# A change to a kernel

A Trainium2 kernel in raw Bass. Each change is traced through the code before it is run; then its result is given, and at the end why.

## The inputs

From the reference program:

~~~python
kernel_name = 'mk_conv_seq_d4_conv_nchw16_r4_045031'
~~~

The reference program's inputs, by name, type and shape:

~~~text
x: float32 [16, 16, 32, 32]
L0_conv_pn_g: float32 [1024]
L0_conv_pn_b: float32 [1024]
L0_conv_Wqk_p: float32 [1024, 2048]
L0_conv_Wv_p: float32 [1024, 1024]
L0_conv_conv_p_w: float32 [128, 1, 3, 3]
L0_conv_conv_p_b: float32 [128]
L0_conv_Wout_p: float32 [1024, 1024]
L0_conv_pln_g: float32 [1024]
L0_conv_pln_b: float32 [1024]
L0_conv_Wqk_w: float32 [1024, 2048]
L0_conv_wn_g: float32 [16384]
L0_conv_wn_b: float32 [16384]
L0_conv_Wv_w: float32 [16384, 1024]
L0_conv_conv_w_w: float32 [128, 1, 3, 3]
L0_conv_conv_w_b: float32 [128]
L0_conv_Wout_w: float32 [1024, 16384]
L1_conv_w1: float32 [16, 16, 3, 3]
L1_conv_b1: float32 [16]
L1_conv_w2: float32 [16, 16, 3, 3]
L1_conv_b2: float32 [16]
L2_conv_w1: float32 [16, 16, 3, 3]
L2_conv_b1: float32 [16]
L2_conv_w2: float32 [16, 16, 3, 3]
L2_conv_b2: float32 [16]
L3_conv_alpha_param: float32 []
L3_conv_beta_param: float32 []
~~~

## The kernel

This version passes the check below. Parts that the changes do not touch are left out, as marked.

~~~python
from contextlib import ExitStack
import concourse.bass as bass
from concourse import mybir
F32 = mybir.dt.float32
ALU = mybir.AluOpType
ACT = mybir.ActivationFunctionType
AX = mybir.AxisListType
P = 128
B, C, S = 16, 16, 32
HEADS = 8
PS = 8
PPW = S // PS
TOK = B * PPW * PPW
PD = PS * PS * C
WD = S * S * C
DH = PD // HEADS
KC = PD // P
TT = TOK // P
NBLK = TT * HEADS
BL = B // TT
G = 4
RG = S // G
WP = S + 2
ROWF = WP * B
ROW = S * B
NSLOT = 4
SLOTF = KC * 1024
HALFF = SLOTF // 2
QUARTERF = SLOTF // 4
PREFIX = ["q", "V0", "V1", "V2", "V3", "V4", "k", "V5", "V6", "V7", "v", "wq", "V8", "V9", "wk", "V10", "o",
          "V11", "V12", "V13", "V14", "V15"]
AFTER_Q = NSLOT + PREFIX.index("q")
NV = WD // P // KC
NO = WD // 1024
STEPS = 10
NCH = 4
CC = C // NCH
EARLY = 24
SLOTS = STEPS * NCH
LN_EPS, D_EPS, DT = 1e-5, 1e-6, 0.01
LN2 = 0.6931471805599453
NCONV = 4
WS = 2
EDGES = (0, 6, 12, 18, 24, 28, 32)
SLOTS_OF = tuple(e // WS for e in EDGES[1:])
WAVES = len(SLOTS_OF)
NPIECE = 4
QUAD = 32
def columns(w, layer):
    return (0 if w == 0 else EDGES[w] - 1 - layer), (S if w == WAVES - 1 else EDGES[w + 1] - 1 - layer)
CONV_INSIDE = {3: (0, 0), 4: (0, 1), 5: (0, 2), 6: (1, 0), 7: (1, 1), 8: (1, 2), 9: (2, 0), 10: (2, 1), 11: (2, 2),
               12: (3, 0), 13: (3, 2), 14: (4, 1), 15: (4, 3)}
CONV_AHEAD = {14: (4, 0)}
CONV_AFTER = {5: [(0, 3)], 8: [(1, 3)], 11: [(2, 3)], 12: [(3, 1)], 13: [(3, 3)], 14: [(4, 2)],
              15: [(5, layer) for layer in range(NCONV)]}
CONV_ORDER = [c for s_ in range(NO) for c in [d[s_] for d in (CONV_AHEAD, CONV_INSIDE) if s_ in d] + CONV_AFTER.get(s_, [])]
assert CONV_ORDER == [(w, layer) for w in range(WAVES) for layer in range(NCONV)]
def halo_rows(eng, copy, shifts, w, layer, source, waits, halo_sem):
    a_, b_ = columns(w, layer)
    src, halo = source
    at = slice(a_ * B, b_ * B)
    cols = lambda part, g0, g1, dw: src[part, g0:g1, a_ + dw:b_ + dw, :].rearrange("p g w b -> p g (w b)")
    for semaphore, count in waits:
        eng.wait_ge(semaphore, count)
    for dw in shifts:
        copy(halo[dw * QUAD:(dw + 1) * QUAD, 1:G, at], cols(slice(P - QUAD, P), 0, G - 1, dw)).then_inc(halo_sem, 1)
    for n, dw in enumerate(shifts):
        eng.wait_ge(halo_sem, (w * NCONV + layer) * 2 * len(shifts) + n + 1)
        copy(halo[dw * QUAD:dw * QUAD + C, 0:G - 1, at], cols(slice(0, C), 1, G, dw)).then_inc(halo_sem, 1)
def parts(x):
    return [(2, S)] if x < NCH - 1 else [(2, S // 2 + 1), (S // 2 + 1, S)]
def early_columns(half):
    return (EARLY, S) if half else (0, EARLY)
def conv_done(w, layer):
    return w * NCONV // 2 + layer // 2 + 1
PARAMS = [("pn_g", KC), ("pn_b", KC), ("pln_g", KC), ("pln_b", KC), ("wn_g", P), ("wn_b", P),
# ... lines 77 to 81 left out
    _at += _w
NPARAM = _at
UX = ((1, "SV"), (-1, "-SV"))
UY = ((0, "2DV"), (1, "DV"), (-1, "DV"))
UXY = ((2, "DS"), (1, "2DS"), (-1, "-2DS"), (-2, "-DS"))
UYY = ((0, "6DD"), (1, "4DD"), (-1, "4DD"), (2, "DD"), (-2, "DD"))
UXX = ((0, "-2SS"), (2, "SS"), (-2, "SS"))
MATS = ["SV", "-SV", "DV", "2DV", "SS", "-2SS", "DS", "2DS", "-2DS", "-DS", "DD", "4DD", "6DD"]
NF = (S - 2) * B
EDGE_BANK = (3, 4, 0, 1)
REST_BANK = (7, 7, 6, 5)
TURN0_BANK = {1: 0, 2: 2, 3: 4}
X3_AT = (2, 1, 3, 4)
MIXED, OUTER, STEP = 2, 3, 7
ONE, MINUS_TWO, ALPHA, BETA = range(2 * len(MATS), 2 * len(MATS) + 4)
NVM = (BETA + 1) * S
TURNS = NCH - 1
SEL = 2 * S - RG
class Slot:
    def __init__(self, k):
        self.k, self.q, self.live = k, k % 2, 1 <= k <= SLOTS
        self.i, self.c = (k - 1) // NCH, (k - 1) % NCH
        self.first = self.i == 0
def build(nc, x_patch, x_window, x_conv, params, wqk_p, wv_p, wout_p, wqk_w, wv_w, wout_w,
          conv_band, conv_halo, vmats, edge, select, image, out):
    with ExitStack() as ctx:
        def sb(name, cols):
            return ctx.enter_context(nc.sbuf_tensor(name, [P, cols], F32))
        def sem(name):
            return ctx.enter_context(nc.semaphore(name))
# ... lines 112 to 124 left out
        bank = ctx.enter_context(nc.psum_tensor("bank", [P, 8, 512], F32))
        def par(name):
            a, b = COL[name]
            return prm[:, a:b]
# ... lines 129 to 131 left out
        def quarter(k, n):
            return ring[:, (4 * (k % NSLOT) + n) * QUARTERF:(4 * (k % NSLOT) + n + 1) * QUARTERF].rearrange("p (k n) -> p k n", k=KC)
# ... lines 134 to 147 left out
        at = [0]
        def sm(cols):
            at[0] += cols
            return small[:, at[0] - cols:at[0]]
# ... lines 152 to 162 left out
        ld_patch, ld_prm, ld_win, ld_img = sem("ld_patch"), sem("ld_prm"), sem("ld_win"), sem("ld_img")
        ld_half = [sem(f"ld_half{r}") for r in range(2 * NSLOT)]
        ld_band, ld_vm, ld_edge, ld_sel = sem("ld_band"), sem("ld_vm"), sem("ld_edge"), sem("ld_sel")
        pe = {n: sem("pe_" + n) for n in (
            "slot_used", "patch_mean", "patch_var", "win_mean", "pool", "win_var", "pl_mean", "pl_var", "qkv",
            "scores", "vt", "pt", "attn", "out", "ds", "conv", "fld1", "fld2", "fldxy", "step", "hn", "edge", "chunk", "turn0")}
        ve = {n: sem("ve_" + n) for n in (
            "order", "consts", "patch_centred", "fl", "pool_sums", "win_sums", "win_centred", "win_sq_sums", "xw", "pl_sums",
            "pl_sq_sums", "pln", "negmax", "prob", "pf", "dsl", "stage", "conv", "bank_turn", "img",
            "clip1", "clipxy", "clip2", "slope", "outer", "khk", "khh", "u", "pad", "scales", "mats", "fin", "halo", "u_in", "band", "turn0")}
        ac = {n: sem("ac_" + n) for n in (
            "order", "patch_sq", "patch_std", "fl", "win_sq", "win_std", "pl_std", "qkv", "vt", "exp", "pt", "rows",
            "wwk", "wv", "conv", "p2", "sqr", "sqxy", "lnw", "psq", "w15", "ln", "invk", "invh", "low", "high", "x3",
            "halo", "u_in", "turn0")}
        po = {n: sem("po_" + n) for n in ("zero", "bandz", "padz", "cxy", "m", "num", "cross", "clip_k", "clip_h", "turnz")}
        st_image, ld_u = sem("st_image"), [sem(f"ld_u{c}") for c in range(NCH)]
        ld_turn = [[sem(f"ld_turn{t}_{c}") for c in range(NCH)] for t in range(1, NCH)]
        ld_last, st_out = [sem(f"ld_last{n}") for n in range(NPIECE)], sem("st_out")
        block = ctx.enter_context(nc.Block())
        CB = (RG + 2) * C
        bands = reg_c[:, 0:3 * NCONV * CB].rearrange("p (m n) -> p m n", n=CB)
        hmats = xw[:, 0:2 * NCONV * P].rearrange("p (m n) -> p m n", n=P)
        NB, NH = 3 * NCONV * 3 * C, NCONV * C
# ... lines 186 to 188 left out
        def halo_source(layer):
            return (xa4, halo_of[0]) if layer % 2 == 0 else (xb4, halo_of[1])
        def halo_waits(w, layer):
            if layer == 0:
                return [(ve["stage"], SLOTS_OF[w]), (po["zero"], 4)]
            before = ve if layer % 2 == 0 else ac
            return [(before["conv"], conv_done(w, layer - 1))]
        la = [0]
        def arena(cols):
            la[0] += cols
            return ring[:, la[0] - cols:la[0]]
        u = [reg_a[:, x * ROWF:(x + 1) * ROWF] for x in range(3)] + [reg_g[:, 0:ROWF]]
        u3 = lambda c: u[c].rearrange("p (w b) -> p w b", b=B)
        x3 = arena(NCH * ROW).rearrange("p (x n) -> p x n", x=NCH)
        edge_m = arena(P)
        dual = lambda cols: [arena(cols) for _ in range(2)]
        vm, sel = arena(NVM), arena(C * SEL)
        turned = arena(TURNS * NCH * ROWF).rearrange("p (t c n) -> p t c n", t=TURNS, c=NCH)
        u_in = lambda c: u[c][:, B:(S + 1) * B]
        u_half = lambda c, half: u[c][:, B + early_columns(half)[0] * B:B + early_columns(half)[1] * B]
        f01, f34, mix = dual(2 * NF), dual(2 * NF), dual(NF)
        p2, cxy, cross, mxy, sqm, num, slope, lnw = (dual(NF) for _ in range(8))
        ab, den, inv_h, kh = dual(2 * NF), dual(2 * NF), dual(NF), dual(2 * NF)
        clip_k, clip_h, low = dual(NF), dual(NF), dual(NF)
        assert la[0] <= NSLOT * SLOTF
        def bank_set(q):
            return 5 - 5 * q
        def rest_done(x):
            return {1: (ac["u_in"], 1), 3: (ac["u_in"], 2), 2: (ve["u_in"], 1), 0: (ve["u_in"], 2)}[x]
        def pair(q):
            return bank[:, bank_set(q):bank_set(q) + 2, 0:NF]
        def mat(n, quad):
            return vm[quad * QUAD:(quad + 1) * QUAD, n * S:(n + 1) * S]
        def half_ready(eng, k, h):
            eng.wait_ge(ld_half[2 * (k % NSLOT) + h], 16 * (k // NSLOT + 1 + (h == 1 and k % NSLOT == AFTER_Q % NSLOT and k >= AFTER_Q)))
        k1 = len(PREFIX)
        thin_kinds = [kind for kind in PREFIX if kind[0] in "Vw"]
        U_W = 2 * (max(thin_kinds.index("wq"), thin_kinds.index("wk")) + 1)
        U_V = 2 * len(thin_kinds)
        U_ALL = U_V + 2 * NO
        def released(k, h):
            kind = PREFIX[k] if k < k1 else None
            if kind in ("q", "k", "v"):
                return pe["qkv"], 4 * ("q", "k", "v").index(kind) + 2 * (h + 1)
            if kind == "o":
                return pe["out"], 2 * (h + 1)
            return pe["slot_used"], 2 * (thin_kinds.index(kind) if kind else len(thin_kinds) + k - k1) + h + 1
        @block.sync
        def _(sp):
# ... lines 238 to 272 left out
            sp.wait_ge(pe["slot_used"], U_ALL)
            sp.dma_start(vm[:, 0:ALPHA * S], vmats).then_inc(ld_vm, 16)
            sp.dma_start(sel, select).then_inc(ld_sel, 16)
            sp.dma_start(edge_m, edge).then_inc(ld_edge, 16)
            sp.wait_ge(po["padz"], 2)
            sp.wait_ge(ve["conv"], conv_done(WAVES - 2, NCONV - 1))
            to = image.rearrange("(c g r) n -> c g r n", c=C, g=G)
            for r in range(RG):
                sp.dma_start(to[:, :, r, :], xa4[r * C:(r + 1) * C, :, 1:1 + EARLY, :]).then_inc(st_image, 16)
            sp.wait_ge(st_image, 16 * RG)
            def early(x):
                sp.dma_start(u_half(x, 0), image[x * P:(x + 1) * P, :]).then_inc(ld_u[x], 16)
# ... lines 285 to 292 left out
            def turn(c):
                for t in range(1, NCH):
                    cut_ = QUAD * t
                    sp.dma_start(turned[cut_:P, t - 1, c, :], u[c][0:P - cut_, :]).then_inc(ld_turn[t - 1][c], 16)
                    sp.dma_start(turned[0:cut_, t - 1, c, :], u[c][P - cut_:P, :]).then_inc(ld_turn[t - 1][c], 16)
# ... lines 298 to 312 left out
        def _(te):
            def all_sum(dst, src, ready, value, signal):
                te.wait_ge(ready, value)
                te.matmul(dst, ones[:, :], src, start=True, stop=True).then_inc(pe[signal], 1)
# ... lines 317 to 347 left out
            def v_slot(s):
                k = PREFIX.index(f"V{s}")
                thin(k, lambda c: xw[:, (s * KC + c) * B:(s * KC + c) * B + 2 * B], 7, 0, s == 0, False)
            def keep_busy(times):
                for _ in range(times):
                    te.matmul(bank[:, 6, :], ones[:, :], prm[:, 0:512], start=True, stop=True)
# ... lines 354 to 369 left out
            def w_slot(kind):
                te.wait_ge(ve["pln"], 1)
                thin(PREFIX.index(kind), lambda c: pln[:, c * 2 * B:(c + 1) * 2 * B], 6, 256 * ("wq", "wk").index(kind), True, True)
# ... lines 373 to 441 left out
            te.matmul(bank[:, 3, 0:64], reg_b[:, 0:P], ident.rearrange("p (g b) -> p g b", g=G)[:, :, 0:B],
                      start=True, stop=True).then_inc(pe["ds"], 1)
            for n in range(11, NV):
                v_slot(n)
            def conv(w, layer):
# ... lines 447 to 460 left out
                for dw in range(3):
                    te.matmul(out_(0, G), bands[:, layer * 3 + dw, C:C + P], src[:, :, a_ + dw:b_ + dw, :],
                              start=(dw == 0), stop=False, skip_group_check=True)
                te.wait_ge(ac["halo"], 2 * (w * NCONV + layer + 1))
                te.wait_ge(ve["halo"], 4 * (w * NCONV + layer + 1))
                te.matmul(out_(0, G - 1), hmats[0:6 * C, layer, :], halo[0:6 * C, 0:G - 1, a_ * B:b_ * B],
                          start=False, stop=True, skip_group_check=True)
                te.matmul(out_(G - 1, G), hmats[0:6 * C, layer + NCONV, :], halo[0:6 * C, G - 1, a_ * B:b_ * B],
                          start=False, stop=True, skip_group_check=True).then_inc(pe["conv"], 1)
            for s_ in range(NO):
                i, m = s_ // NSLOT, s_ % NSLOT
                te.wait_ge(ve["bank_turn"], s_ + 1)
                if s_ == SLOTS_OF[0]:
                    te.wait_ge(ve["band"], 2 * G + 3)
                if s_ in CONV_AHEAD:
                    conv(*CONV_AHEAD[s_])
# ... lines 477 to 481 left out
            te.wait_ge(ve["conv"], conv_done(WAVES - 1, NCONV - 1))
            def chunk_rest(x, to, t):
                for g in range(G):
                    for j in range(CC):
                        from_ = (x * CC + j) * SEL + (G - 1 - g) * RG
                        at_ = slice(QUAD * ((j + t) % NCH), QUAD * ((j + t) % NCH + 1))
                        ins = te.matmul(bank[at_, to, 0:(S - EARLY) * B], sel[:, from_:from_ + S],
                                        xa4[:, g, 1 + EARLY:1 + S, :], start=(g == 0), stop=(g == G - 1), skip_group_check=True)
                return ins
            chunk_rest(1, REST_BANK[1], 0).then_inc(pe["chunk"], 1)
            for t in (2, 1, 3):
                chunk_rest(0, TURN0_BANK[t], t).then_inc(pe["turn0"], 1)
            def stencil(field, a, t, terms, n):
                off, m = terms[n]
                m = MATS.index(m) + (0 if a.first else len(MATS))
                whole = (u[a.c] if t == 0 else turned[:, t - 1, a.c, :]).rearrange("p (w b) -> p w b", b=B)
                for j in range(NCH):
                    at_ = slice(QUAD * ((j + t) % NCH), QUAD * ((j + t) % NCH + 1))
                    last = te.matmul(bank[QUAD * j:QUAD * (j + 1), field, 0:NF], mat(m, (j + t) % NCH), whole[at_, 2 + off:S + off, :],
                                     start=(n == 0), stop=(n == len(terms) - 1), skip_group_check=True)
                return last
            def add(to, m, from_, start, stop):
                for j in range(NCH):
                    at_ = slice(QUAD * j, QUAD * (j + 1))
                    last = te.matmul(bank[at_, to, 0:NF], mat(m, j), from_[at_, :], start=start, stop=stop, skip_group_check=True)
                return last
            def slot_step(k):
                now, old, older = Slot(k), Slot(k - 1), Slot(k - 2)
                if old.live:
                    te.wait_ge(ld_turn[2][old.c], 32 * (old.i + 1))
                    if old.k == 1:
                        te.wait_ge(ve["turn0"], 2)
                    if old.k > 1:
                        te.wait_ge(ve["clip2"], old.k - 1)
                    stencil(OUTER + 1, old, 3, UYY, 0)
                    stencil(MIXED, old, 2, UXY, 2)
                    if old.k > 1:
                        te.wait_ge(ve["clip2"], old.k - 1)
                    stencil(OUTER, old, 1, UXX, 0)
                    stencil(MIXED, old, 2, UXY, 3).then_inc(pe["fldxy"], 1)
                if older.live:
                    te.wait_ge(ve["outer"], older.k)
                    add(bank_set(older.q) + 1, ONE, ab[older.q][:, 0:NF], True, False)
                if old.live:
# ... lines 526 to 531 left out
                if older.live:
                    te.wait_ge(po["cross"], older.k)
                    add(bank_set(older.q) + 1, MINUS_TWO, cross[older.q], False, True).then_inc(pe["hn"], 1)
                if old.live:
                    stencil(OUTER + 1, old, 3, UYY, 3)
                if now.live:
                    te.wait_ge(ld_turn[1][now.c], 32 * (now.i + 1))
                    if now.k == 1:
                        te.wait_ge(ve["turn0"], 1)
                    if now.k > 1:
                        te.wait_ge(ve["clipxy"], now.k - 1)
                    stencil(MIXED, now, 2, UXY, 0)
                if old.live:
# ... lines 545 to 551 left out
                if now.live:
                    stencil(MIXED, now, 2, UXY, 1)
                    te.wait_ge(ld_turn[0][now.c], 32 * (now.i + 1))
                    if now.k == 1:
                        te.wait_ge(ac["turn0"], 1)
                    if now.k > 2:
                        te.wait_ge(ve["khk"], now.k - 2)
                    if now.k == 2:
                        te.wait_ge(*rest_done(3))
                    stencil(bank_set(now.q), now, 1, UY, 0)
                if older.live:
                    te.wait_ge(po["clip_k"], older.k)
                    if older.k > 1:
                        te.wait_ge(ve["u"], older.k - 1)
                    add(STEP, ALPHA, clip_k[older.q], True, False)
                if now.live:
                    if now.k > 2:
                        te.wait_ge(ve["khh"], now.k - 2)
                    elif now.k == 2:
                        te.wait_ge(*rest_done(2))
                    stencil(bank_set(now.q) + 1, now, 2, UX, 0)
                    stencil(bank_set(now.q), now, 1, UY, 1)
                if older.live:
                    te.wait_ge(po["clip_h"], older.k)
                    add(STEP, BETA, clip_h[older.q], False, True).then_inc(pe["step"], 1)
                if now.live:
                    stencil(bank_set(now.q) + 1, now, 2, UX, 1)
                    stencil(bank_set(now.q), now, 1, UY, 2).then_inc(pe["fld1"], 1)
            te.wait_ge(ld_vm, 16)
            te.wait_ge(ve["mats"], 2)
            for k in range(1, SLOTS + 2):
                slot_step(k)
            te.wait_ge(ld_edge, 16)
            for x in range(NCH):
                if x == NCH - 1:
                    slot_step(SLOTS + 2)
                if x < 2:
                    te.wait_ge(ve["clip2"], SLOTS)
                else:
                    te.wait_ge(ve["khk"], SLOTS - 1)
                    te.wait_ge(ve["khh"], SLOTS - 1)
                te.wait_ge(ve["u"], SLOTS - NCH + x + 1)
                for n, (a_, b_) in enumerate(parts(x)):
                    te.matmul(bank[:, EDGE_BANK[x] + n, 0:(b_ - a_) * B], edge_m, u[x][:, a_ * B:b_ * B],
                              start=True, stop=True).then_inc(pe["edge"], 1)
        @block.vector
        def _(v):
            n_order = [0]
            def then(ins):
                n_order[0] += 1
                ins.then_inc(ve["order"], 1)
                v.wait_ge(ve["order"], n_order[0])
            def kb(row, k):
                return row.unsqueeze(1).to_broadcast([P, k, row.shape[1]])
# ... lines 606 to 660 left out
            for n in range(4):
# ... lines 662 to 664 left out
                then(v.scalar_tensor_tensor(prob[:, 4 * n:4 * n + 4, :],
                                            bank[:, n, :].rearrange("p (i k) -> p i k", k=P), DH ** -0.5,
                                            kb(par("mask"), 4), ALU.mult, ALU.add))
            v.tensor_reduce(negmax, prob, AX.X, ALU.max, negate=True).then_inc(ve["negmax"], 1)
            v.wait_ge(ac["vt"], 4)
            then(v.tensor_scalar(reg_g[:, :], reg_f[:, :], par("cp_w")[:, 4:5], par("cp_b"), ALU.mult, ALU.add))
# ... lines 671 to 725 left out
            then(v.tensor_scalar(reg_b[:, 0:64], ones[:, 0:64], ds[:, 0:1], None, ALU.mult))
            v.tensor_scalar(reg_b[:, 64:128], ones[:, 0:64], ds[:, 1:2], None, ALU.mult).then_inc(ve["dsl"], 1)
            v.wait_ge(pe["ds"], 1)
            for t in range(TT):
# ... lines 730 to 744 left out
            for n in range(2):
                taps = band_of[n].rearrange("p (m n) -> p m n", n=3 * C)
                for j in range(G):
                    q0, r = j * QUAD, 2 * j + n
                    o = bands[q0:q0 + QUAD, :, r * C:(r + 3) * C]
                    if n:
                        v.wait_ge(ve["band"], j + 1)
                        v.tensor_tensor(o, o, taps[q0:q0 + QUAD], ALU.add).then_inc(ve["band"], 1)
                    else:
                        v.tensor_copy(o, taps[q0:q0 + QUAD]).then_inc(ve["band"], 1)
            v.wait_ge(ac["wv"], 1)
            wv_s, w0, t1, t2 = (reg_b[:, 256 * n:256 * n + 256] for n in range(4))
# ... lines 757 to 767 left out
            for o, which in ((hmats[0:6 * C, 0:NCONV, P - C:P], "even"), (hmats[0:6 * C, 0:NCONV, 0:C], "odd"),
                             (hmats[0:6 * C, NCONV:, 0:C], "odd")):
                v.tensor_scalar(o, halo_in, par(which)[0:6 * C], None, ALU.mult).then_inc(ve["band"], 1)
            def conv(w, layer):
                a_, b_ = columns(w, layer)
                v.wait_ge(pe["conv"], w * NCONV + layer + 1)
                xv = xa4[:, :, 1 + a_:1 + b_, :]
                v.scalar_tensor_tensor(
                    xv, bank[:, layer % 2, 0:G * (b_ - a_) * B].rearrange("p (g w b) -> p g w b", g=G, b=B),
                    par("conv_b")[:, layer:layer + 1], xv, ALU.add, ALU.add).then_inc(ve["conv"], 1)
            for n in ("alpha", "beta"):
                then(v.scalar_tensor_tensor(par(n), par(n), -1.0, par(n), ALU.mult, ALU.max))
            v.tensor_scalar(dt_ab, prm[:, COL["alpha"][0]:COL["beta"][1]], DT, None, ALU.mult).then_inc(ve["scales"], 1)
            def halo_and_conv(w, layer):
                halo_rows(v, v.tensor_copy, (1, 2), w, layer, halo_source(layer), halo_waits(w, layer), ve["halo"])
                if layer % 2:
                    conv(w, layer)
            for s_ in range(NO):
# ... lines 786 to 792 left out
                v.wait_ge(ve["bank_turn"], s_ + NSLOT + 1)
                xv = xa4[:, :, 1 + WS * s_:1 + WS * (s_ + 1), :]
                got = tr.rearrange("p (g w b) -> p g w b", g=G, b=2 * B)[:, :, :, 0:B]
                v.tensor_tensor(xv, xv, got, ALU.add).then_inc(ve["stage"], 1)
                for w, layer in CONV_AFTER.get(s_, ()):
                    halo_and_conv(w, layer)
            def rest_in(x):
                v.wait_ge(pe["chunk"], {2: 2, 0: 4}[x])
                v.tensor_copy(u_half(x, 1), bank[:, REST_BANK[x], 0:(S - EARLY) * B]).then_inc(ve["u_in"], 1)
            def slot_step(k):
                now, old, older = Slot(k), Slot(k - 1), Slot(k - 2)
                two = lambda a_: a_.rearrange("p (x n) -> p x n", x=2)
                if old.live:
                    v.wait_ge(ac["p2"], old.k)
                    v.wait_ge(ac["sqr"], old.k)
                    v.scalar_tensor_tensor(slope[old.q], pair(old.q)[:, 1, :], 1.0, p2[old.q], ALU.add, ALU.add).then_inc(ve["slope"], 1)
                    v.wait_ge(pe["fld2"], old.k)
                    v.tensor_scalar(two(f34[old.q]), bank[:, OUTER:OUTER + 2, 0:NF], 10.0, -10.0, ALU.min, ALU.max).then_inc(ve["clip2"], 1)
                    v.wait_ge(ve["clip2"], old.k)
                    v.scalar_tensor_tensor(two(ab[old.q]), pair(old.q), 1.0, two(f34[old.q]), ALU.add, ALU.mult).then_inc(ve["outer"], 1)
                    if old.k == 1:
                        rest_in(0)
                if now.live:
                    v.wait_ge(pe["fld1"], now.k)
                    v.tensor_scalar(two(f01[now.q]), pair(now.q), 10.0, -10.0, ALU.min, ALU.max).then_inc(ve["clip1"], 1)
                    v.wait_ge(pe["fldxy"], now.k)
                    v.tensor_scalar(mix[now.q], bank[:, MIXED, 0:NF], 10.0, -10.0, ALU.min, ALU.max).then_inc(ve["clipxy"], 1)
                    if now.k == 1:
                        rest_in(2)
                if older.live:
                    v.wait_ge(ac["high"], older.k)
                    if older.first:
                        v.wait_ge(ac["x3"], X3_AT[older.c])
                    inner = u[older.c][:, 2 * B:S * B]
                    v.scalar_tensor_tensor(inner, bank[:, STEP, 0:NF], DT, inner, ALU.subtract, ALU.add).then_inc(ve["u"], 1)
                if old.live:
                    v.wait_ge(po["num"], old.k)
                    v.wait_ge(ac["invk"], old.k)
                    v.tensor_tensor(kh[old.q][:, 0:NF], num[old.q], pair(old.q)[:, 0, :], ALU.mult).then_inc(ve["khk"], 1)
                if older.live:
                    if older.k <= SLOTS - NCH:
                        v.wait_ge(ve["u"], older.k)
                        image_ = u3(older.c)
                        v.tensor_copy(image_[:, 1:S + 1:S - 1, :], image_[:, 2:S:S - 3, :]).then_inc(ve["pad"], 1)
                if old.live:
                    v.wait_ge(pe["hn"], old.k)
                    v.wait_ge(ac["invh"], old.k)
                    v.tensor_tensor(kh[old.q][:, NF:2 * NF], pair(old.q)[:, 1, :], inv_h[old.q], ALU.mult).then_inc(ve["khh"], 1)
            v.wait_ge(ld_vm, 16)
            for n, m in enumerate((ALPHA, BETA)):
                v.tensor_scalar(vm[:, m * S:(m + 1) * S], vm[:, ONE * S:(ONE + 1) * S], dt_ab[:, n:n + 1], None, ALU.mult).then_inc(ve["mats"], 1)
            for n, t in enumerate((2, 3)):
                v.wait_ge(pe["turn0"], 2 * n + 1)
                v.tensor_copy(turned[:, t - 1, 0, B + EARLY * B:B + S * B], bank[:, TURN0_BANK[t], 0:(S - EARLY) * B]).then_inc(ve["turn0"], 1)
            v.wait_ge(po["padz"], 2)
            v.wait_ge(ve["scales"], 1)
            def finish(x):
                v.wait_ge(ac["x3"], NCH)
                x3c = x3[:, x, :].rearrange("p (w b) -> p w b", b=B)
                for n, (a_, b_) in enumerate(parts(x)):
                    v.wait_ge(pe["edge"], x + n + 1)
                    got = bank[:, EDGE_BANK[x] + n, 0:(b_ - a_) * B].rearrange("p (w b) -> p w b", b=B)
                    inner = x3c[:, a_ - 1:b_ - 1, :]
                    v.scalar_tensor_tensor(inner, got, 0.7, inner, ALU.mult, ALU.add).then_inc(ve["fin"], 1)
                    w0, w1 = (0 if a_ == 2 else S - 1), (S if b_ == S else 1)
                    step, from_ = max(w1 - w0 - 1, 1), (b_ - a_ - 1 if a_ > 2 else 0)
                    rim = x3c[:, w0:w1:step, :]
                    v.scalar_tensor_tensor(rim, got[:, from_::max(b_ - a_ - 1, 1), :] if w1 - w0 > 1 else got[:, from_:from_ + 1, :], 0.7,
                                           rim, ALU.mult, ALU.add).then_inc(ve["fin"], 1)
            for k in range(1, SLOTS + 2):
                slot_step(k)
            for x in range(NCH - 1):
                finish(x)
            slot_step(SLOTS + 2)
            finish(NCH - 1)
        @block.scalar
        def _(a):
            a.dma_start(prm[:, :], params).then_inc(ld_prm, 16)
            nc.scalar.preload_act_table_set("sqrt_and_others")
            a.wait_ge(ve["consts"], 1)
            for h in range(2):
                at_h = slice(h * KC * TOK // 2, (h + 1) * KC * TOK // 2)
                a.wait_ge(ve["patch_centred"], h + 1)
                a.activation(reg_b[:, at_h], reg_a[:, at_h], ACT.Square).then_inc(ac["patch_sq"], 1)
            a.wait_ge(pe["patch_var"], 1)
            a.activation(rstd_p, bank[:, 1, 0:TOK], ACT.Sqrt, bias=eps_ln, scale=1.0 / PD).then_inc(ac["patch_std"], 1)
            a.wait_ge(ld_prm, 16)
            for c in range(KC):
                a.wait_ge(ve["fl"], c + 1)
                a.activation(fl[:, c, :], fl[:, c, :], ACT.Identity, bias=par("pn_b")[:, c:c + 1]).then_inc(ac["fl"], 1)
            a.wait_ge(ve["win_centred"], 1)
            a.activation(reg_g[:, :], xw[:, 0:P * B], ACT.Square).then_inc(ac["win_sq"], 1)
            for n in range(4):
                if n == 1:
                    a.wait_ge(pe["pl_var"], 1)
                    a.activation(pl_rstd, bank[:, 1, 0:B], ACT.Sqrt, bias=eps_ln, scale=1.0 / PD).then_inc(ac["pl_std"], 1)
                if n == 2:
                    a.wait_ge(pe["win_var"], 1)
                    a.activation(wrstd, bank[:, 2, 0:B], ACT.Sqrt, bias=eps_ln, scale=1.0 / WD).then_inc(ac["win_std"], 1)
                a.wait_ge(pe["qkv"], n + 1)
                a.activation(reg_c[:, n * 512:(n + 1) * 512], bank[:, 4 + n % 2, :], ACT.Copy).then_inc(ac["qkv"], 1)
# ... lines 894 to 925 left out
            for w, layer in CONV_ORDER:
                a_, b_ = columns(w, layer)
                halo_rows(a, lambda o, i: a.activation(o, i, ACT.Copy), (0,), w, layer, halo_source(layer),
                          halo_waits(w, layer), ac["halo"])
                if layer % 2:
                    continue
                a.wait_ge(pe["conv"], w * NCONV + layer + 1)
                a.activation(xb4[:, :, 1 + a_:1 + b_, :],
                             bank[:, layer % 2, 0:G * (b_ - a_) * B].rearrange("p (g w b) -> p g w b", g=G, b=B),
                             ACT.Relu, bias=par("conv_b")[:, layer:layer + 1]).then_inc(ac["conv"], 1)
            def rest_in(x):
                a.wait_ge(pe["chunk"], {1: 1, 3: 3}[x])
                a.activation(u_half(x, 1), bank[:, REST_BANK[x], 0:(S - EARLY) * B], ACT.Copy).then_inc(ac["u_in"], 1)
            def share(x):
                a.wait_ge(ld_u[x], 16)
                a.wait_ge(*rest_done(x))
                a.activation(x3[:, x, :], u_in(x), ACT.Copy, scale=0.3).then_inc(ac["x3"], 1)
            def slot_step(k):
                now, old, older = Slot(k), Slot(k - 1), Slot(k - 2)
                if old.live:
                    a.wait_ge(ve["clip1"], old.k)
                    a.activation(pair(old.q), f01[old.q].rearrange("p (x n) -> p x n", x=2), ACT.Square).then_inc(ac["sqr"], 1)
                    if old.k == 1:
                        rest_in(3)
                    a.wait_ge(ve["clipxy"], old.k)
                    a.activation(sqm[old.q], mix[old.q], ACT.Square).then_inc(ac["sqxy"], 1)
                    a.wait_ge(ve["slope"], old.k)
                    a.activation(lnw[old.q], slope[old.q], ACT.Ln, bias=D_EPS).then_inc(ac["lnw"], 1)
                    a.wait_ge(ve["slope"], old.k)
                    a.activation(den[old.q][:, 0:NF], slope[old.q], ACT.Square).then_inc(ac["psq"], 1)
                    a.wait_ge(ac["lnw"], old.k)
                    a.activation(den[old.q][:, NF:2 * NF], lnw[old.q], ACT.Exp, bias=LN2, scale=1.5).then_inc(ac["w15"], 1)
                if older.live:
                    a.wait_ge(pe["step"], older.k)
                    a.activation(low[older.q], bank[:, STEP, 0:NF], ACT.Relu, bias=DT, scale=-1.0).then_inc(ac["low"], 1)
                if old.live:
                    a.wait_ge(ac["psq"], old.k)
                    a.wait_ge(ac["w15"], old.k)
                    a.activation(den[old.q], den[old.q], ACT.Ln, bias=D_EPS).then_inc(ac["ln"], 1)
                if older.live:
                    a.wait_ge(ac["low"], older.k)
                    a.activation(bank[:, STEP, 0:NF], low[older.q], ACT.Relu, bias=2 * DT, scale=-1.0).then_inc(ac["high"], 1)
                if now.live:
                    a.wait_ge(ve["clip1"], now.k)
                    a.activation(p2[now.q], f01[now.q][:, 0:NF], ACT.Square).then_inc(ac["p2"], 1)
                if old.live:
                    a.wait_ge(ve["outer"], old.k)
                    a.wait_ge(ac["ln"], old.k)
                    a.activation(pair(old.q)[:, 0, :], den[old.q][:, 0:NF], ACT.Exp, scale=-1.0).then_inc(ac["invk"], 1)
                    if old.k == 1:
                        for x in (0, 2, 3):
                            share(x)
                    a.wait_ge(ac["ln"], old.k)
                    a.activation(inv_h[old.q], den[old.q][:, NF:2 * NF], ACT.Exp, scale=-1.0).then_inc(ac["invh"], 1)
            a.wait_ge(po["padz"], 2)
            rest_in(1)
            a.wait_ge(pe["turn0"], 2)
            a.activation(turned[:, 0, 0, B + EARLY * B:B + S * B], bank[:, TURN0_BANK[1], 0:(S - EARLY) * B], ACT.Copy).then_inc(ac["turn0"], 1)
            share(1)
            for k in range(1, SLOTS + 3):
                slot_step(k)
        @block.gpsimd
        def _(p):
            p.memset(xa[:, :], 0.0).then_inc(po["zero"], 1)
            p.wait_ge(pe["scores"], 4)
            p.memset(reg_d[:, :], 0.0).then_inc(po["zero"], 1)
            p.wait_ge(ve["img"], TT)
            p.memset(bands, 0.0).then_inc(po["bandz"], 1)
            p.wait_ge(po["bandz"], 1)
            p.dma_start(band_in, conv_band).then_inc(ld_band, 16)
            p.dma_start(reg_g[0:6 * C, NB:NB + NH], conv_halo).then_inc(ld_band, 16)
            p.wait_ge(pe["slot_used"], U_V)
            p.memset(hmats, 0.0).then_inc(po["bandz"], 1)
            p.memset(reg_e[:, :], 0.0).then_inc(po["zero"], 1)
            p.wait_ge(ve["pf"], 4)
            p.memset(reg_f[:, :], 0.0).then_inc(po["zero"], 1)
            p.memset(reg_a[:, :], 0.0).then_inc(po["padz"], 1)
            p.wait_ge(ve["band"], 2 * G + 3)
            p.memset(reg_g[:, :], 0.0).then_inc(po["padz"], 1)
            p.wait_ge(pe["slot_used"], U_ALL)
            p.memset(turned[:, :, 0, :].rearrange("p t (w b) -> p t w b", b=B)[:, :, 0:S + 2:S + 1, :], 0.0).then_inc(po["turnz"], 1)
            def slot_step(k):
                now, old = Slot(k), Slot(k - 1)
                if old.live:
                    p.wait_ge(ve["clipxy"], old.k)
                    p.wait_ge(po["cxy"], old.k)
                    p.tensor_tensor(cross[old.q], cxy[old.q], mix[old.q], ALU.mult).then_inc(po["cross"], 1)
                    p.wait_ge(ve["clip2"], old.k)
                    p.tensor_tensor(mxy[old.q], f34[old.q][:, 0:NF], f34[old.q][:, NF:2 * NF], ALU.mult).then_inc(po["m"], 1)
                    p.wait_ge(ac["sqxy"], old.k)
                    p.wait_ge(po["m"], old.k)
                    p.tensor_tensor(num[old.q], mxy[old.q], sqm[old.q], ALU.subtract).then_inc(po["num"], 1)
                if now.live:
                    p.wait_ge(ve["clip1"], now.k)
                    p.tensor_tensor(cxy[now.q], f01[now.q][:, 0:NF], f01[now.q][:, NF:2 * NF], ALU.mult).then_inc(po["cxy"], 1)
                if old.live:
                    p.wait_ge(ve["khk"], old.k)
                    p.tensor_scalar(clip_k[old.q], kh[old.q][:, 0:NF], 5.0, -5.0, ALU.min, ALU.max).then_inc(po["clip_k"], 1)
                    p.wait_ge(ve["khh"], old.k)
                    p.tensor_scalar(clip_h[old.q], kh[old.q][:, NF:2 * NF], 5.0, -5.0, ALU.min, ALU.max).then_inc(po["clip_h"], 1)
            for k in range(1, SLOTS + 2):
                slot_step(k)
    return nc
def vertical_operators(np):
    sv = np.eye(S) * 2 + np.eye(S, k=1) + np.eye(S, k=-1)
    dv = np.eye(S, k=1) - np.eye(S, k=-1)
    edge = np.eye(S)
    edge[0], edge[S - 1] = edge[1], edge[S - 2]
    ops = {"SV": sv / 8, "DV": dv / 8, "SS": sv @ sv / 64, "DS": dv @ sv / 64, "DD": dv @ dv / 64}
    def op(name):
        factor = name[:-2]
        return {"": 1, "-": -1}.get(factor) or int(factor), ops[name[-2:]]
    mats = [(op(n)[0] * op(n)[1]).T for n in MATS] + [(op(n)[0] * op(n)[1] @ edge).T for n in MATS] + [np.eye(S), -2 * np.eye(S)]
    return (np.tile(np.concatenate(mats, 1), (NCH, 1)).astype(np.float32), np.kron(np.eye(CC), edge.T).astype(np.float32))
def kernel(**inputs):
# ... lines 1041 to 1061 left out
    d["conv_band"] = np.tile(conv_w[:, :, :, ::-1, :].transpose(2, 0, 4, 3, 1).reshape(C, 3 * NCONV * 3 * C), (RG, 1))
# ... lines 1063 to 1066 left out
    cols = {
# ... lines 1068 to 1073 left out
        "conv_b": np.tile(conv_b.T, (RG, 1)),
# ... lines 1075 to 1087 left out
    for n in ("x_patch", "x_window", "x_conv", "params", "wqk_p", "wv_p", "wout_p", "wqk_w", "wv_w", "wout_w",
# ... lines 1089 to 1091 left out
        args.append(nc.dram_tensor(n, arrays[n].shape, F32, kind="ExternalInput").ap())
    args.append(nc.dram_tensor("image", (C * S, EARLY * B), F32).ap())
    args.append(nc.dram_tensor("out", (NCH * P, ROW), F32, kind="ExternalOutput").ap())
# ... lines 1095 to 1099 left out
~~~

## The check

Each version is built for the chip and then run in the instruction-level simulator with its race detector on. The run must end, and the outputs must be finite and agree with the reference within bounds. A version can fail by a data race, a semaphore race, a deadlock, NaN or inf, wrong values, a read of memory that it has not written, or a refusal by the build. The simulator fills memory that was never written with NaN and refuses most reads of bytes that still belong to an earlier tile.

## Change 1, to the kernel above

~~~diff
--- before.py
+++ after.py
@@ -88,7 +88,8 @@
 UXX = ((0, "-2SS"), (2, "SS"), (-2, "SS"))
 MATS = ["SV", "-SV", "DV", "2DV", "SS", "-2SS", "DS", "2DS", "-2DS", "-DS", "DD", "4DD", "6DD"]
 NF = (S - 2) * B
-EDGE_BANK = (3, 4, 0, 1)
+EDGE_BANK = (2, 0, 1, 3)
+LAST_HN, LAST_STEP = (6, 2), (7, 5)
 REST_BANK = (7, 7, 6, 5)
 TURN0_BANK = {1: 0, 2: 2, 3: 4}
 X3_AT = (2, 1, 3, 4)
@@ -169,7 +170,7 @@
         ve = {n: sem("ve_" + n) for n in (
             "order", "consts", "patch_centred", "fl", "pool_sums", "win_sums", "win_centred", "win_sq_sums", "xw", "pl_sums",
             "pl_sq_sums", "pln", "negmax", "prob", "pf", "dsl", "stage", "conv", "bank_turn", "img",
-            "clip1", "clipxy", "clip2", "slope", "outer", "khk", "khh", "u", "pad", "scales", "mats", "fin", "halo", "u_in", "band", "turn0")}
+            "clip1", "clipxy", "clip2", "slope", "outer", "khk", "khh", "u", "pad", "scales", "mats", "fin", "shift", "halo", "u_in", "band", "turn0")}
         ac = {n: sem("ac_" + n) for n in (
             "order", "patch_sq", "patch_std", "fl", "win_sq", "win_std", "pl_std", "qkv", "vt", "exp", "pt", "rows",
             "wwk", "wv", "conv", "p2", "sqr", "sqxy", "lnw", "psq", "w15", "ln", "invk", "invh", "low", "high", "x3",
@@ -211,6 +212,7 @@
         ab, den, inv_h, kh = dual(2 * NF), dual(2 * NF), dual(NF), dual(2 * NF)
         clip_k, clip_h, low = dual(NF), dual(NF), dual(NF)
         assert la[0] <= NSLOT * SLOTF
+        halves = (slice(0, NF // 2), slice(NF // 2, NF))
         def bank_set(q):
             return 5 - 5 * q
         def rest_done(x):
@@ -500,11 +502,14 @@
                     last = te.matmul(bank[QUAD * j:QUAD * (j + 1), field, 0:NF], mat(m, (j + t) % NCH), whole[at_, 2 + off:S + off, :],
                                      start=(n == 0), stop=(n == len(terms) - 1), skip_group_check=True)
                 return last
-            def add(to, m, from_, start, stop):
+            def add(to, m, from_, start, stop, cols=slice(0, NF)):
                 for j in range(NCH):
                     at_ = slice(QUAD * j, QUAD * (j + 1))
-                    last = te.matmul(bank[at_, to, 0:NF], mat(m, j), from_[at_, :], start=start, stop=stop, skip_group_check=True)
+                    last = te.matmul(bank[at_, to, cols], mat(m, j), from_[at_, cols], start=start, stop=stop, skip_group_check=True)
                 return last
+            def edge_of(x):
+                te.wait_ge(ve["u"], SLOTS - NCH + x + 1)
+                te.matmul(bank[:, EDGE_BANK[x], 0:NF], edge_m, u[x][:, 2 * B:S * B], start=True, stop=True).then_inc(pe["edge"], 1)
             def slot_step(k):
                 now, old, older = Slot(k), Slot(k - 1), Slot(k - 2)
                 if old.live:
@@ -559,6 +564,10 @@
                     if now.k == 2:
                         te.wait_ge(*rest_done(3))
                     stencil(bank_set(now.q), now, 1, UY, 0)
+                if old.k == SLOTS:
+                    te.wait_ge(ld_edge, 16)
+                    te.wait_ge(ve["clipxy"], SLOTS)
+                    edge_of(0)
                 if older.live:
                     te.wait_ge(po["clip_k"], older.k)
                     if older.k > 1:
@@ -581,19 +590,36 @@
             te.wait_ge(ve["mats"], 2)
             for k in range(1, SLOTS + 2):
                 slot_step(k)
-            te.wait_ge(ld_edge, 16)
-            for x in range(NCH):
-                if x == NCH - 1:
-                    slot_step(SLOTS + 2)
-                if x < 2:
-                    te.wait_ge(ve["clip2"], SLOTS)
-                else:
-                    te.wait_ge(ve["khk"], SLOTS - 1)
-                    te.wait_ge(ve["khh"], SLOTS - 1)
-                te.wait_ge(ve["u"], SLOTS - NCH + x + 1)
-                for n, (a_, b_) in enumerate(parts(x)):
-                    te.matmul(bank[:, EDGE_BANK[x] + n, 0:(b_ - a_) * B], edge_m, u[x][:, a_ * B:b_ * B],
-                              start=True, stop=True).then_inc(pe["edge"], 1)
+            last = Slot(SLOTS)
+            te.wait_ge(ve["khk"], SLOTS - 1)
+            edge_of(1)
+            te.wait_ge(ve["clip2"], SLOTS)
+            for n, cols in enumerate(halves):
+                te.matmul(bank[:, EDGE_BANK[last.c] + n, 0:NF // 2], edge_m, u[last.c][:, 2 * B:S * B][:, cols],
+                          start=True, stop=False, skip_group_check=True)
+            te.wait_ge(ve["outer"], SLOTS)
+            for n, cols in enumerate(halves):
+                if n == 1:
+                    te.wait_ge(ve["fin"], 2)
+                add(LAST_HN[n], ONE, ab[last.q][:, 0:NF], True, False, cols)
+                add(LAST_HN[n], ONE, ab[last.q][:, NF:2 * NF], False, False, cols)
+                if n == 0:
+                    te.wait_ge(po["cross"], SLOTS)
+                add(LAST_HN[n], MINUS_TWO, cross[last.q], False, True, cols).then_inc(pe["hn"], 1)
+            te.wait_ge(po["clip_k"], SLOTS)
+            te.wait_ge(ve["u"], SLOTS - 1)
+            for n, cols in enumerate(halves):
+                if n == 1:
+                    te.wait_ge(ve["khk"], SLOTS)
+                add(LAST_STEP[n], ALPHA, clip_k[last.q], True, False, cols)
+                te.wait_ge(po["clip_h"], SLOTS + n)
+                add(LAST_STEP[n], BETA, clip_h[last.q], False, True, cols).then_inc(pe["step"], 1)
+            te.wait_ge(ve["khh"], SLOTS - 1)
+            edge_of(2)
+            for n, cols in enumerate(halves):
+                te.wait_ge(ac["high"], SLOTS + n)
+                te.matmul(bank[:, EDGE_BANK[last.c] + n, 0:NF // 2], edge_m, slope[last.q][:, cols],
+                          start=False, stop=True, skip_group_check=True).then_inc(pe["edge"], 1)
         @block.vector
         def _(v):
             n_order = [0]
@@ -799,6 +825,19 @@
             def rest_in(x):
                 v.wait_ge(pe["chunk"], {2: 2, 0: 4}[x])
                 v.tensor_copy(u_half(x, 1), bank[:, REST_BANK[x], 0:(S - EARLY) * B]).then_inc(ve["u_in"], 1)
+            def finish(x):
+                v.wait_ge(ac["x3"], NCH)
+                x3c = x3[:, x, :].rearrange("p (w b) -> p w b", b=B)
+                for n, (a_, b_) in enumerate(parts(x)):
+                    v.wait_ge(pe["edge"], x + n + 1)
+                    got = bank[:, EDGE_BANK[x] + n, 0:(b_ - a_) * B].rearrange("p (w b) -> p w b", b=B)
+                    inner = x3c[:, a_ - 1:b_ - 1, :]
+                    v.scalar_tensor_tensor(inner, got, 0.7, inner, ALU.mult, ALU.add).then_inc(ve["fin"], 1)
+                    w0, w1 = (0 if a_ == 2 else S - 1), (S if b_ == S else 1)
+                    step, from_ = max(w1 - w0 - 1, 1), (b_ - a_ - 1 if a_ > 2 else 0)
+                    rim = x3c[:, w0:w1:step, :]
+                    v.scalar_tensor_tensor(rim, got[:, from_::max(b_ - a_ - 1, 1), :] if w1 - w0 > 1 else got[:, from_:from_ + 1, :], 0.7,
+                                           rim, ALU.mult, ALU.add).then_inc(ve["fin"], 1)
             def slot_step(k):
                 now, old, older = Slot(k), Slot(k - 1), Slot(k - 2)
                 two = lambda a_: a_.rearrange("p (x n) -> p x n", x=2)
@@ -810,6 +849,8 @@
                     v.tensor_scalar(two(f34[old.q]), bank[:, OUTER:OUTER + 2, 0:NF], 10.0, -10.0, ALU.min, ALU.max).then_inc(ve["clip2"], 1)
                     v.wait_ge(ve["clip2"], old.k)
                     v.scalar_tensor_tensor(two(ab[old.q]), pair(old.q), 1.0, two(f34[old.q]), ALU.add, ALU.mult).then_inc(ve["outer"], 1)
+                    if old.k == SLOTS:
+                        finish(0)
                     if old.k == 1:
                         rest_in(0)
                 if now.live:
@@ -834,10 +875,17 @@
                         v.wait_ge(ve["u"], older.k)
                         image_ = u3(older.c)
                         v.tensor_copy(image_[:, 1:S + 1:S - 1, :], image_[:, 2:S:S - 3, :]).then_inc(ve["pad"], 1)
-                if old.live:
+                if old.live and old.k < SLOTS:
                     v.wait_ge(pe["hn"], old.k)
                     v.wait_ge(ac["invh"], old.k)
                     v.tensor_tensor(kh[old.q][:, NF:2 * NF], pair(old.q)[:, 1, :], inv_h[old.q], ALU.mult).then_inc(ve["khh"], 1)
+                elif old.live:
+                    v.wait_ge(ac["invh"], SLOTS)
+                    for n, cols in enumerate(halves):
+                        v.wait_ge(pe["hn"], SLOTS + n)
+                        v.tensor_tensor(kh[old.q][:, NF:2 * NF][:, cols], bank[:, LAST_HN[n], cols], inv_h[old.q][:, cols], ALU.mult).then_inc(ve["khh"], 1)
+                        if n == 0:
+                            finish(1)
             v.wait_ge(ld_vm, 16)
             for n, m in enumerate((ALPHA, BETA)):
                 v.tensor_scalar(vm[:, m * S:(m + 1) * S], vm[:, ONE * S:(ONE + 1) * S], dt_ab[:, n:n + 1], None, ALU.mult).then_inc(ve["mats"], 1)
@@ -846,24 +894,11 @@
                 v.tensor_copy(turned[:, t - 1, 0, B + EARLY * B:B + S * B], bank[:, TURN0_BANK[t], 0:(S - EARLY) * B]).then_inc(ve["turn0"], 1)
             v.wait_ge(po["padz"], 2)
             v.wait_ge(ve["scales"], 1)
-            def finish(x):
-                v.wait_ge(ac["x3"], NCH)
-                x3c = x3[:, x, :].rearrange("p (w b) -> p w b", b=B)
-                for n, (a_, b_) in enumerate(parts(x)):
-                    v.wait_ge(pe["edge"], x + n + 1)
-                    got = bank[:, EDGE_BANK[x] + n, 0:(b_ - a_) * B].rearrange("p (w b) -> p w b", b=B)
-                    inner = x3c[:, a_ - 1:b_ - 1, :]
-                    v.scalar_tensor_tensor(inner, got, 0.7, inner, ALU.mult, ALU.add).then_inc(ve["fin"], 1)
-                    w0, w1 = (0 if a_ == 2 else S - 1), (S if b_ == S else 1)
-                    step, from_ = max(w1 - w0 - 1, 1), (b_ - a_ - 1 if a_ > 2 else 0)
-                    rim = x3c[:, w0:w1:step, :]
-                    v.scalar_tensor_tensor(rim, got[:, from_::max(b_ - a_ - 1, 1), :] if w1 - w0 > 1 else got[:, from_:from_ + 1, :], 0.7,
-                                           rim, ALU.mult, ALU.add).then_inc(ve["fin"], 1)
             for k in range(1, SLOTS + 2):
                 slot_step(k)
-            for x in range(NCH - 1):
-                finish(x)
-            slot_step(SLOTS + 2)
+            v.tensor_scalar(x3[:, NCH - 1, :], x3[:, NCH - 1, :], -0.7 * DT, None, ALU.add).then_inc(ve["shift"], 1)
+            finish(2)
+            v.wait_ge(ve["shift"], 1)
             finish(NCH - 1)
         @block.scalar
         def _(a):
@@ -982,8 +1017,14 @@
             a.wait_ge(pe["turn0"], 2)
             a.activation(turned[:, 0, 0, B + EARLY * B:B + S * B], bank[:, TURN0_BANK[1], 0:(S - EARLY) * B], ACT.Copy).then_inc(ac["turn0"], 1)
             share(1)
-            for k in range(1, SLOTS + 3):
+            for k in range(1, SLOTS + 2):
                 slot_step(k)
+            last = Slot(SLOTS)
+            for n, cols in enumerate(halves):
+                a.wait_ge(pe["step"], SLOTS + n)
+                a.activation(low[last.q][:, cols], bank[:, LAST_STEP[n], cols], ACT.Relu, bias=DT, scale=-1.0).then_inc(ac["low"], 1)
+                a.wait_ge(ac["low"], SLOTS + n)
+                a.activation(slope[last.q][:, cols], low[last.q][:, cols], ACT.Relu, bias=2 * DT, scale=-1.0).then_inc(ac["high"], 1)
         @block.gpsimd
         def _(p):
             p.memset(xa[:, :], 0.0).then_inc(po["zero"], 1)
@@ -1021,8 +1062,13 @@
                 if old.live:
                     p.wait_ge(ve["khk"], old.k)
                     p.tensor_scalar(clip_k[old.q], kh[old.q][:, 0:NF], 5.0, -5.0, ALU.min, ALU.max).then_inc(po["clip_k"], 1)
-                    p.wait_ge(ve["khh"], old.k)
-                    p.tensor_scalar(clip_h[old.q], kh[old.q][:, NF:2 * NF], 5.0, -5.0, ALU.min, ALU.max).then_inc(po["clip_h"], 1)
+                    if old.k < SLOTS:
+                        p.wait_ge(ve["khh"], old.k)
+                        p.tensor_scalar(clip_h[old.q], kh[old.q][:, NF:2 * NF], 5.0, -5.0, ALU.min, ALU.max).then_inc(po["clip_h"], 1)
+                    else:
+                        for n, cols in enumerate(halves):
+                            p.wait_ge(ve["khh"], SLOTS + n)
+                            p.tensor_scalar(clip_h[old.q][:, cols], kh[old.q][:, NF:2 * NF][:, cols], 5.0, -5.0, ALU.min, ALU.max).then_inc(po["clip_h"], 1)
             for k in range(1, SLOTS + 2):
                 slot_step(k)
     return nc
~~~

### Trace

1. Hunks in order.
 - Constants: `EDGE_BANK` becomes (2, 0, 1, 3); `LAST_HN` (6, 2) and `LAST_STEP` (7, 5) are new.
 - One new semaphore, `ve["shift"]`.
 - `halves`: columns 0:240 and 240:480.
 - Tensor: `add` gains `cols`; `edge_of(x)` is new; `edge_of(0)` enters `slot_step(41)`; the edge loop and `slot_step(42)` become straight code, with banks 0 to 7, `pe["hn"]`, `pe["step"]`, `pe["edge"]`.
 - Vector: `finish` moves up; `finish(0)` and `finish(1)` enter `slot_step(41)`; the last `khh` is halved; `slot_step(42)` and its `ve["u"]` increment go; `x3[:, 3, :]` gets a shift.
 - Scalar: `slot_step(42)` becomes two halves of low/high, the latter into `slope[0]`.
 - GpSimd: the last `clip_h` is halved.

2. Constants. SLOTS = 40. Slot 40 has q = 0, c = 3, pair banks 5 and 6. Slot 39 has q = 1, c = 2, banks 0 and 1. NF = 480. `parts(x)` for x < 3 is (2, 32), 480 columns; `parts(3)` is (2, 17) and (17, 32), 240 each. `u[3][:, 2*B:S*B][:, 240:480]` starts at column 2 + 15 = 17, so the halves match the parts.

3. Does the new arithmetic equal the old? Before, `u = (high - DT) + u`, then `edge_m` on u. Now `edge_m` on the old u (start=True) plus `edge_m` on high (start=False), with `-0.7 * DT` added to `x3[3]`. Each row of `edge` holds a single one, so the constant maps to itself. Inner columns 1:16 and 16:31 with rims 0 and 31 cover all 32 columns, each taking 0.7 times got once. A whole-row shift is therefore exact apart from rounding.

4. `edge_of(0)` in bank 2. Is MIXED still in use? Its last write for slot 40 is `stencil(MIXED, old, 2, UXY, 3).then_inc(pe["fldxy"], 1)`, early in tensor step 41; its reader is the clip signalling `clipxy` 40 in vector step 40. The wait `te.wait_ge(ve["clipxy"], SLOTS)` covers it. u[0] is final at slot 37, and `SLOTS - NCH + 0 + 1` is 37. `ld_edge` is waited beforehand.

5. Can this placement deadlock? Vector step 40 needs `fldxy` 40 and `hn` 39, both issued before `edge_of(0)` in tensor step 41. Vector step 41 stands in `finish(0)` until `edge` 1, after signalling `clip2` 40 and `outer` 40. The printed tensor waits before `edge_of(0)` are `clip2` 39, `outer` 39, `cross` 39, `clipxy` 40 and u 37, all earlier than that point. Lines 526-531 and 545-551 are left out; the printed lines show no wait back on later vector work. Afterwards the tensor engine reaches `step` 39, scalar makes `high` 39, and vector makes u 39. No cycle appears.

6. `edge_of(1)` in bank 0: it waits `khk` 39, the last reader of `pair(1)[:, 0, :]`; the scalar write `invk` 39 precedes that read. u[1] needs 38, which is waited. `edge_of(2)` in bank 1 waits `khh` 39, whose instruction reads bank 1 last, and u 39. Nothing of slot 41 writes either bank, since `now.live` is false.

7. Banks 3 and 4 are seeded after `clip2` 40, the last read of OUTER and OUTER+1. Does another start=True clear their bits before the accumulating matmuls? Starts in between go to banks 6, 2, 7, 5 and 1. The Trainium skill's PSUM page says `first_mm` clears one whole bank in the quadrants written, so banks 3 and 4 keep theirs. Each pair of matmuls covers columns 0:240 of all partitions, so the second adds. The u[3] read here dates from slot 36, covered by u ≥ 38, and no later instruction writes it.

8. Last hn. Half 0 goes to bank 6 after `outer` 40; the scalar squares and the slope and outer reads are behind that. Half 1 goes to bank 2 columns 240:480 after `fin` 2. `finish(0)` is the first to raise `fin`, inner as 1 and rim as 2, so both reads are complete. The second term `ab[:, NF:2*NF]` is written by the same outer instruction; `cross` 40 is waited in trip 0 and persists. `hn` is 39 before, then 40 and 41.

9. khh halves: vector waits `hn` 40 then 41, reads bank 6 then bank 2, and `khh` becomes 40, 41. GpSimd waits 40, 41 and signals `clip_h` 40, 41; it touches only SBUF and each lane keeps its partition. Between the halves `finish(1)` waits `edge` 2, already issued, while the tensor engine may write bank 2 and vector reads banks 6 and 0. Different banks, so no collision. Could khh overwrite `kh[0]` still being read for slot 38? `hn` 40 follows tensor step 41, which waited `clip_h` 39.

10. Last step. Bank 7 half 0: `te.wait_ge(ve["u"], SLOTS - 1)` closes slot 39's read of bank 7, and scalar's write of it was before `high` 39. Bank 5 half 1: `khk` 40 closes the vector read, with `invk` 40 before it. Scalar reads bank 7 while the tensor engine writes bank 5. `step` goes 40, 41. The clip_h wait at 41 depends on `hn` 41, issued earlier, and on `finish(1)`, so it can be met.

11. Scalar tail. It writes `low[0]` halves and waits its own `low` 40, 41 (39 earlier increments). Is `slope[0]` free? Its readers for slot 40 are `lnw` and `psq`, both earlier on the scalar engine and both waited for there; `low` 40 comes from `step` 40, which depends through `hn`, `khh` and `invh` 40 on the Ln of `den` that waited `psq` and `w15` 40, and the Exp signalling `w15` waited `lnw` 40. The vector write was waited as `ve["slope"]` 40. The tensor engine reads after `high` 40 + n.

12. `edge` totals: 1, 2, 3, 4, 5; `finish(x)` waits x + n + 1, giving 1, 2, 3, 4, 5. In `finish(3)` vector reads bank 3 while bank 4 may be written. Banks match `EDGE_BANK[3] + n` = 3, 4. In `finish(2)` it reads bank 1, written once.

13. The shift reads `x3[3]`, written by scalar `share(3)`; vector passed `ac["x3"]` ≥ 4 in `finish(0)`. `v.wait_ge(ve["shift"], 1)` precedes `finish(3)`, as a same-engine read after write needs. `fin` still rises in the order 0, 1, 2, 3 to 10, so output waits on it keep their meaning. Lines 298-312 of the sync engine are left out.

14. Removed waits: old `clip2`, `khk`, `khh` waits all reappear. `ve["u"]` now ends at 39; printed waits ask for at most 39. `pad` never used slot 40. Names `halves`, `last`, `edge_of`, `finish` are defined before use. New operands are fp32: vector and scalar touch PSUM, GpSimd does not. Each PSUM slice fits a bank.

15. Weighing. No printed access is unordered and no count disagrees. The riskiest new access is the second hn half over bank 2, still being read by `finish(0)`; `te.wait_ge(ve["fin"], 2)` closes it. Next is the split accumulation in banks 3 and 4, which no intervening start touches. What remains uncertain lies in the omitted slot_step and sync lines. The forecast is a pass.

Verdict before the run: it passes the check (chance of passing: 90 in 100).

### Result

The version passed the check. It also gave the right result on a Trainium2 chip.

## Why change 1 passed

A near version failed with a data race:

~~~text
PsumBankConflict: PSUM bank conflict (core 0): DVE READ(bank) and the earlier PE WRITE(bank) both use PSUM bank 6, partitions 0-31, and nothing orders them: the earlier instruction is PE instruction #5128 and engine DVE is only synchronized with PE instructions through #5119.
Prior Instruction I-6191 :  PE Matmult out=[dt.float32@bank_set+3312:[[4096, 32], [1, 240]]] in=[dt.float32@ring_set+17520:[[32768, 32], [1, 240]], dt.float32@ring_set+3040:[[32768, 32], [1, 32]]] start_tensor_calc=False stop_tensor_calc=True tile_size=(32, 32) tile_position=(0, 0) 
[cut]
~~~

From that version to this one:

~~~diff
--- before.py
+++ after.py
@@ -90,4 +90,5 @@
 NF = (S - 2) * B
 EDGE_BANK = (2, 0, 1, 3)
+LAST_HN, LAST_STEP = (6, 2), (7, 5)
 REST_BANK = (7, 7, 6, 5)
 TURN0_BANK = {1: 0, 2: 2, 3: 4}
@@ -599,15 +600,19 @@
             te.wait_ge(ve["outer"], SLOTS)
             for n, cols in enumerate(halves):
-                add(bank_set(last.q) + 1, ONE, ab[last.q][:, 0:NF], True, False, cols)
-                add(bank_set(last.q) + 1, ONE, ab[last.q][:, NF:2 * NF], False, False, cols)
+                if n == 1:
+                    te.wait_ge(ve["fin"], 2)
+                add(LAST_HN[n], ONE, ab[last.q][:, 0:NF], True, False, cols)
+                add(LAST_HN[n], ONE, ab[last.q][:, NF:2 * NF], False, False, cols)
                 if n == 0:
                     te.wait_ge(po["cross"], SLOTS)
-                add(bank_set(last.q) + 1, MINUS_TWO, cross[last.q], False, True, cols).then_inc(pe["hn"], 1)
+                add(LAST_HN[n], MINUS_TWO, cross[last.q], False, True, cols).then_inc(pe["hn"], 1)
             te.wait_ge(po["clip_k"], SLOTS)
             te.wait_ge(ve["u"], SLOTS - 1)
             for n, cols in enumerate(halves):
-                add(STEP, ALPHA, clip_k[last.q], True, False, cols)
+                if n == 1:
+                    te.wait_ge(ve["khk"], SLOTS)
+                add(LAST_STEP[n], ALPHA, clip_k[last.q], True, False, cols)
                 te.wait_ge(po["clip_h"], SLOTS + n)
-                add(STEP, BETA, clip_h[last.q], False, True, cols).then_inc(pe["step"], 1)
+                add(LAST_STEP[n], BETA, clip_h[last.q], False, True, cols).then_inc(pe["step"], 1)
             te.wait_ge(ve["khh"], SLOTS - 1)
             edge_of(2)
@@ -879,5 +884,5 @@
                     for n, cols in enumerate(halves):
                         v.wait_ge(pe["hn"], SLOTS + n)
-                        v.tensor_tensor(kh[old.q][:, NF:2 * NF][:, cols], pair(old.q)[:, 1, cols], inv_h[old.q][:, cols], ALU.mult).then_inc(ve["khh"], 1)
+                        v.tensor_tensor(kh[old.q][:, NF:2 * NF][:, cols], bank[:, LAST_HN[n], cols], inv_h[old.q][:, cols], ALU.mult).then_inc(ve["khh"], 1)
                         if n == 0:
                             finish(1)
@@ -1018,5 +1023,5 @@
             for n, cols in enumerate(halves):
                 a.wait_ge(pe["step"], SLOTS + n)
-                a.activation(low[last.q][:, cols], bank[:, STEP, cols], ACT.Relu, bias=DT, scale=-1.0).then_inc(ac["low"], 1)
+                a.activation(low[last.q][:, cols], bank[:, LAST_STEP[n], cols], ACT.Relu, bias=DT, scale=-1.0).then_inc(ac["low"], 1)
                 a.wait_ge(ac["low"], SLOTS + n)
                 a.activation(slope[last.q][:, cols], low[last.q][:, cols], ACT.Relu, bias=2 * DT, scale=-1.0).then_inc(ac["high"], 1)
~~~

The place most easily broken is the split hn of slot 40. The tensor engine builds half 1 while the vector engine reads half 0 for `khh`. `LAST_HN = (6, 2)` puts the halves in different banks, so `bank[:, LAST_HN[n], cols]` reads bank 6 while bank 2 is written.

The near version kept both halves in `bank_set(last.q) + 1`, bank 6. Its message fits. Offset 3312 is 6 * 512 + 240, column 240 of bank 6, with 240 columns and stop set: the first `MINUS_TWO` matmul of half 1. Instruction #5119 is nine before #5128, and half 1 has four, four, then this one, so #5119 closes half 0 and signals `hn` 40. The vector read is likely half 0's `khh` product, since it waited only for that count.

As what the two accesses share, the message names the bank and the partitions; the Trainium skill's PSUM page gives the rule: two engines conflict on one bank and quadrant even at disjoint columns.

Bank 2 is free because `te.wait_ge(ve["fin"], 2)` follows both reads of `finish(0)`. `LAST_STEP = (7, 5)` separates the scalar read likewise, with `te.wait_ge(ve["khk"], SLOTS)` guarding bank 5. What the near version's bank 7 sharing would report is not run.

The trace in hindsight. The forecast was right. Steps 8 to 10 decided it: they put the hn halves in banks 6 and 2, the step halves in 7 and 5, and named `fin` 2 and `khk` 40.

Step 5 is false in its list: "The printed tensor waits before `edge_of(0)` are `clip2` 39, `outer` 39, `cross` 39, `clipxy` 40 and u 37". `ld_turn[2][3]` at 32 * 10 = 320 and `ld_edge` at 16 are printed there too. Neither changes the outcome.

Step 5 rested partly on omitted `slot_step` lines and step 13 on omitted sync lines. The simulator pass settles both doubts for the simulator, and the correct result on the chip agrees with it.

To carry over. When one PSUM result is split into column halves so that one engine reads the first while the tensor engine writes the second, check that the halves are in different banks and that each reused bank's last reader is waited for.
